# Start of the expert stage: first transpose in two halves, separate completion semaphores for row metadata, an earlier padding fill and one vector-engine wait dropped

A Trainium2 kernel in raw Bass, reviewed for correctness before it was run.

## The reference

~~~python
import numpy as np
import jax
import jax.numpy as jnp
def _softmax(x, axis=-1):
    return jax.nn.softmax(x, axis=axis)
def _gelu(x):
    return jax.nn.gelu(x, approximate=True)
def _silu(x):
    return jax.nn.silu(x)
def _sigmoid(x):
    return jax.nn.sigmoid(x)
def _layernorm(x, axis=-1, eps=1e-05):
    m = jnp.mean(x, axis=axis, keepdims=True)
    v = jnp.var(x, axis=axis, keepdims=True)
    return (x - m) / jnp.sqrt(v + eps)
def _scatter_add(tgt, idx, src, axis=0):
    return tgt.at[idx].add(src)
def _segment_sum(src, seg, n):
    return jax.ops.segment_sum(src, seg, n)
kernel_name = 'mk_lm_tower_d1_tok_ids1024_r4_ae537c'
def setup_inputs(seed: int=0):
    np.random.seed(seed)
    _w = jnp.asarray
    def _rec_inputs():
        import jax
        import jax.numpy as jnp
        _rk = jax.random.key(seed)
        x = jax.random.randint(jax.random.fold_in(_rk, 1), (2, 2048), 0, 64, jnp.int32)
        return x
    x = _rec_inputs()
    def _L0_tok_setup():
        import jax, jax.numpy as jnp
        import numpy as np
        N_FFT = 64
        HOP = 64
        NUM_FREQ = N_FFT // 2 + 1
        def _stft_mag(sig, window):
            L = sig.shape[1]
            pad = N_FFT // 2
            x = jnp.pad(sig, ((0, 0), (pad, pad)), mode='reflect')
            n_frames = 1 + L // HOP
            idx = jnp.arange(n_frames)[:, None] * HOP + jnp.arange(N_FFT)[None, :]
            frames = x[:, idx] * window
            spec = jnp.fft.rfft(frames, axis=-1)
            r, im = (spec.real, spec.imag)
            m2 = r * r + im * im
            mag = jnp.where(m2 == 0, 0.0, jnp.sqrt(jnp.where(m2 == 0, 1.0, m2)))
            return (mag, n_frames)
        def _linear_interp_last(feat, out_len):
            in_len = feat.shape[-1]
            coord = jnp.clip((jnp.arange(out_len) + 0.5) * (in_len / out_len) - 0.5, 0.0, in_len - 1.0)
            i0 = jnp.floor(coord).astype(jnp.int32)
            i1 = jnp.minimum(i0 + 1, in_len - 1)
            w = (coord - i0).astype(feat.dtype)
            return feat[..., i0] * (1.0 - w) + feat[..., i1] * w
        key = jax.random.key(seed)
        k0, k1, k2 = jax.random.split(key, 3)
        B, L, V, d_model = (2, 256, 64, 256)
        d_emb = int(d_model * 0.7)
        d_stft = d_model - d_emb
        input_ids = jax.random.randint(k0, (B, L), 0, V)
        emb_table = jax.random.normal(k1, (V, d_emb), jnp.float32) * 0.02
        proj_w = jax.random.normal(k2, (d_stft, V * NUM_FREQ), jnp.float32) * 0.02
        proj_b = jnp.zeros((d_stft,), jnp.float32)
        n = jnp.arange(N_FFT, dtype=jnp.float32)
        window = 0.5 * (1.0 - jnp.cos(2.0 * jnp.pi * n / N_FFT))
        return {'input_ids': input_ids, 'emb_table': emb_table, 'proj_w': proj_w, 'proj_b': proj_b, 'window': window}
    _L0_tok_all = _L0_tok_setup()
    _L0_tok_in = {k: v for k, v in _L0_tok_all.items() if k in ('emb_table', 'proj_w', 'proj_b', 'window')}
    del _L0_tok_all
    def _L0_attn_setup():
        import jax, jax.numpy as jnp
        import numpy as np
        H = 256
        W_CTX = 2
        def _local_attention(x, Wq, bq, Wk, bk, Wv, bv):
            B, S, Hd = x.shape
            Q = x @ Wq + bq
            K = x @ Wk + bk
            V = x @ Wv + bv
            w = W_CTX
            win = 2 * w + 1
            idx = jnp.arange(S)[:, None] + jnp.arange(-w, w + 1)[None, :]
            valid = (idx >= 0) & (idx < S)
            idx_c = jnp.clip(idx, 0, S - 1)
            Kw = K[:, idx_c]
            Vw = V[:, idx_c]
            scores = jnp.einsum('bsh,bswh->bsw', Q, Kw) / jnp.sqrt(jnp.float32(Hd))
            scores = jnp.where(valid[None], scores, -jnp.inf)
            probs = jax.nn.softmax(scores, axis=-1)
            return jnp.einsum('bsw,bswh->bsh', probs, Vw)
        key = jax.random.key(seed)
        ks = jax.random.split(key, 7)
        B, S = (4, 512)
        sd = 1.0 / np.sqrt(H)
        inp = {'sequence_output': jax.random.normal(ks[0], (B, S, H), dtype=jnp.float32), 'Wq': jax.random.uniform(ks[1], (H, H), jnp.float32, -sd, sd), 'bq': jax.random.uniform(ks[2], (H,), jnp.float32, -sd, sd), 'Wk': jax.random.uniform(ks[3], (H, H), jnp.float32, -sd, sd), 'bk': jax.random.uniform(ks[4], (H,), jnp.float32, -sd, sd), 'Wv': jax.random.uniform(ks[5], (H, H), jnp.float32, -sd, sd), 'bv': jax.random.uniform(ks[6], (H,), jnp.float32, -sd, sd)}
        return inp
    _L0_attn_all = _L0_attn_setup()
    _L0_attn_in = {k: v for k, v in _L0_attn_all.items() if k in ('Wq', 'bq', 'Wk', 'bk', 'Wv', 'bv')}
    del _L0_attn_all
    def _L0_ffn_setup():
        import math
        import jax, jax.numpy as jnp
        import numpy as np
        E = 8
        K = 2
        CF = 1.25
        D = 256
        F = 512
        B, S = (4, 512)
        key = jax.random.key(seed)
        ks = jax.random.split(key, 8)
        sd = 1.0 / math.sqrt(D)
        sf = 1.0 / math.sqrt(F)
        return {'x': jax.random.normal(ks[0], (B, S, D), jnp.float32), 'router_w': jax.random.normal(ks[1], (D, E), jnp.float32) * sd, 'router_b': jnp.zeros((E,), jnp.float32), 'w1': jax.random.normal(ks[2], (E, D, F), jnp.float32) * sd, 'b1': jax.random.normal(ks[3], (E, F), jnp.float32) * 0.01, 'w2': jax.random.normal(ks[4], (E, F, D), jnp.float32) * sf, 'b2': jax.random.normal(ks[5], (E, D), jnp.float32) * 0.01}
    _L0_ffn_all = _L0_ffn_setup()
    _L0_ffn_in = {k: v for k, v in _L0_ffn_all.items() if k in ('router_w', 'router_b', 'w1', 'b1', 'w2', 'b2')}
    del _L0_ffn_all
    return {'x': x, 'L0_tok_emb_table': _L0_tok_in['emb_table'], 'L0_tok_proj_w': _L0_tok_in['proj_w'], 'L0_tok_proj_b': _L0_tok_in['proj_b'], 'L0_tok_window': _L0_tok_in['window'], 'L0_attn_Wq': _L0_attn_in['Wq'], 'L0_attn_bq': _L0_attn_in['bq'], 'L0_attn_Wk': _L0_attn_in['Wk'], 'L0_attn_bk': _L0_attn_in['bk'], 'L0_attn_Wv': _L0_attn_in['Wv'], 'L0_attn_bv': _L0_attn_in['bv'], 'L0_ffn_router_w': _L0_ffn_in['router_w'], 'L0_ffn_router_b': _L0_ffn_in['router_b'], 'L0_ffn_w1': _L0_ffn_in['w1'], 'L0_ffn_b1': _L0_ffn_in['b1'], 'L0_ffn_w2': _L0_ffn_in['w2'], 'L0_ffn_b2': _L0_ffn_in['b2']}
def reference(x, L0_tok_emb_table, L0_tok_proj_w, L0_tok_proj_b, L0_tok_window, L0_attn_Wq, L0_attn_bq, L0_attn_Wk, L0_attn_bk, L0_attn_Wv, L0_attn_bv, L0_ffn_router_w, L0_ffn_router_b, L0_ffn_w1, L0_ffn_b1, L0_ffn_w2, L0_ffn_b2):
    import jax
    import jax.numpy as jnp
    def _L0_tok_ref(input_ids, emb_table, proj_w, proj_b, window):
        import jax, jax.numpy as jnp
        import numpy as np
        N_FFT = 64
        HOP = 64
        NUM_FREQ = N_FFT // 2 + 1
        def _stft_mag(sig, window):
            L = sig.shape[1]
            pad = N_FFT // 2
            x = jnp.pad(sig, ((0, 0), (pad, pad)), mode='reflect')
            n_frames = 1 + L // HOP
            idx = jnp.arange(n_frames)[:, None] * HOP + jnp.arange(N_FFT)[None, :]
            frames = x[:, idx] * window
            spec = jnp.fft.rfft(frames, axis=-1)
            r, im = (spec.real, spec.imag)
            m2 = r * r + im * im
            mag = jnp.where(m2 == 0, 0.0, jnp.sqrt(jnp.where(m2 == 0, 1.0, m2)))
            return (mag, n_frames)
        def _linear_interp_last(feat, out_len):
            in_len = feat.shape[-1]
            coord = jnp.clip((jnp.arange(out_len) + 0.5) * (in_len / out_len) - 0.5, 0.0, in_len - 1.0)
            i0 = jnp.floor(coord).astype(jnp.int32)
            i1 = jnp.minimum(i0 + 1, in_len - 1)
            w = (coord - i0).astype(feat.dtype)
            return feat[..., i0] * (1.0 - w) + feat[..., i1] * w
        B, L = input_ids.shape
        V = emb_table.shape[0]
        word_embeds = emb_table[input_ids]
        sig = jax.nn.one_hot(input_ids, V, dtype=jnp.float32)
        sig = jnp.transpose(sig, (0, 2, 1)).reshape(B * V, L)
        mag, T = _stft_mag(sig, window)
        feat = mag.reshape(B, V, T, NUM_FREQ).transpose(0, 3, 1, 2)
        feat = feat.reshape(B, NUM_FREQ * V, T)
        up = _linear_interp_last(feat, L)
        stft_feat = jnp.transpose(up, (0, 2, 1))
        stft_enc = stft_feat @ proj_w.T + proj_b
        return jnp.concatenate([word_embeds, stft_enc], axis=-1)
    def _L0_attn_ref(sequence_output, Wq, bq, Wk, bk, Wv, bv):
        import jax, jax.numpy as jnp
        import numpy as np
        H = 256
        W_CTX = 2
        def _local_attention(x, Wq, bq, Wk, bk, Wv, bv):
            B, S, Hd = x.shape
            Q = x @ Wq + bq
            K = x @ Wk + bk
            V = x @ Wv + bv
            w = W_CTX
            win = 2 * w + 1
            idx = jnp.arange(S)[:, None] + jnp.arange(-w, w + 1)[None, :]
            valid = (idx >= 0) & (idx < S)
            idx_c = jnp.clip(idx, 0, S - 1)
            Kw = K[:, idx_c]
            Vw = V[:, idx_c]
            scores = jnp.einsum('bsh,bswh->bsw', Q, Kw) / jnp.sqrt(jnp.float32(Hd))
            scores = jnp.where(valid[None], scores, -jnp.inf)
            probs = jax.nn.softmax(scores, axis=-1)
            return jnp.einsum('bsw,bswh->bsh', probs, Vw)
        return _local_attention(sequence_output, Wq, bq, Wk, bk, Wv, bv)
    def _L0_ffn_ref(x, router_w, router_b, w1, b1, w2, b2):
        import math
        import jax, jax.numpy as jnp
        import numpy as np
        E = 8
        K = 2
        CF = 1.25
        D = 256
        F = 512
        B, S = (4, 512)
        b, s, d = x.shape
        xf = x.reshape(-1, d)
        T = b * s
        A = T * K
        cap = max(1, int(math.ceil(CF * A / E)))
        logits = xf @ router_w + router_b
        probs = jax.nn.softmax(logits, axis=-1)
        topk_p, topk_i = jax.lax.top_k(probs, K)
        topk_p = topk_p / jnp.clip(topk_p.sum(-1, keepdims=True), 1e-09)
        a_tok = jnp.repeat(jnp.arange(T), K)
        a_exp = topk_i.reshape(-1)
        a_w = topk_p.reshape(-1)
        order = jnp.argsort(a_exp)
        se, st, sw = (a_exp[order], a_tok[order], a_w[order])
        counts = jnp.bincount(se, length=E)
        starts = jnp.cumsum(counts) - counts
        rank = jnp.arange(A) - starts[se]
        keep = rank < cap
        slot = jnp.where(keep, se * cap + rank, E * cap)
        buf = jnp.zeros((E * cap + 1, d), x.dtype).at[slot].set(xf[st])
        buf = buf[:-1].reshape(E, cap, d)
        h = jax.nn.gelu(jnp.einsum('ecd,edf->ecf', buf, w1) + b1[:, None, :], approximate=False)
        eo = jnp.einsum('ecf,efd->ecd', h, w2) + b2[:, None, :]
        eo_flat = jnp.concatenate([eo.reshape(E * cap, d), jnp.zeros((1, d), x.dtype)], axis=0)
        w = jnp.where(keep, sw, 0.0)[:, None]
        out = jnp.zeros_like(xf).at[st].add(eo_flat[slot] * w)
        return out.reshape(b, s, d)
    h = _L0_tok_ref(x, L0_tok_emb_table, L0_tok_proj_w, L0_tok_proj_b, L0_tok_window)
    h = h + _L0_attn_ref(_layernorm(h, axis=-1), L0_attn_Wq, L0_attn_bq, L0_attn_Wk, L0_attn_bk, L0_attn_Wv, L0_attn_bv)
    h = h + _L0_ffn_ref(_layernorm(h, axis=-1), L0_ffn_router_w, L0_ffn_router_b, L0_ffn_w1, L0_ffn_b1, L0_ffn_w2, L0_ffn_b2)
    return h
_drawn_inputs = setup_inputs
def setup_inputs(seed=0):
    import zlib
    import numpy as np
    out = dict(_drawn_inputs(seed))
    spreads = {'L0_tok_proj_b': (0.0, 0.1), 'L0_ffn_router_b': (0.0, 0.1)}
    factors = {'L0_attn_Wq': 8.0,
     'L0_attn_bq': 38.272,
     'L0_attn_Wk': 8.0,
     'L0_attn_bk': 64.0,
     'L0_ffn_b1': 8.0,
     'L0_ffn_b2': 7.482}
    for name, (base, spread) in spreads.items():
        noise = np.random.default_rng([zlib.crc32(name.encode()), seed]).standard_normal(out[name].shape)
        drawn = base * np.exp(spread * noise) if base else spread * noise
        out[name] = jnp.asarray(drawn.astype(out[name].dtype))
    for name, factor in factors.items():
        out[name] = (out[name] * factor).astype(out[name].dtype)
    return out
~~~

## The kernel before

This version passed the check below.

Parts that the change does not touch are left out, as marked.

~~~python
from contextlib import ExitStack
import numpy as np
import concourse.bass as bass
from concourse import mybir
ALU = mybir.AluOpType
ACT = mybir.ActivationFunctionType
AX = mybir.AxisListType
F32 = mybir.dt.float32
F16 = mybir.dt.float16
BF16 = mybir.dt.bfloat16
I32 = mybir.dt.int32
P = 128
B, L = 2, 2048
TOK = B * L
V, NF, FR = 64, 33, 33
H, DE = 256, 179
DS = H - DE
NFP = 17
KZ = V + FR + 1
GRP, NG = 512, TOK // 512
NT = TOK // P
TPG = GRP // P
WCTX = 2
WIN = GRP + 2 * WCTX
KEYS = P + 2 * WCTX
EVEN = KZ - 2
HW = WIN // 2
OW = H + 8 + 1
E, FF = 8, 512
CAP = 1280
ST = CAP // P
HS = ST // 2
HALF = HS * P
CH = HALF // 2
FT = FF // P
STAGES = 10
EXTRA = 384
XB = 3
GB = 4
HALVES = 2 * E
RING = 16
ROW = H + 16
META = E + 1
FAR = 32768.0
CHUNKS = ((0, 2), (2, 2), (4, 2), (6, 2))
TILES_AFTER = {1: (-1, 2), 2: (-1, 3), 4: (-1, 4), 5: (0, 0), 7: (0, 1)}
EPS = 1e-5
DFT_SCALE = 256.0
X_SCALE = 16.0
W_SCALE = 256.0
FRAMES_PER_BANK = 512 // (2 * NFP)
C_DFT = 0
C_IOTA = C_DFT + 4 * NFP
C_PART = C_IOTA + P
C_ID = C_PART + 1
C_TRI = C_ID + P
C_SUM = C_TRI + P
C_ROW97 = C_SUM + (NG // 2) ** 2
C_TOK = C_ROW97 + KZ
C_PREF = C_TOK + NT
C_BASE = C_PREF + E
C_LIM = C_BASE + E
C_DUMP = C_LIM + E
C_PAD = C_DUMP + 2 * NT
NCONST = C_PAD + ST
def wait(eng, sem, value):
    if isinstance(value, int) and value <= 0:
        return
    eng.wait_ge(sem, value)
def build(nc, ids_frames, ids_win, window, emb, proj_w, proj_b, wq, wk, wv, bqk, bv, wr, br,
          w1, b1, w2, b2, consts, frames_of, masks, out):
    with ExitStack() as ctx:
        def sb(name, shape, dt=F32):
            return ctx.enter_context(nc.sbuf_tensor(name, shape, dt))
        def sem(name):
            return ctx.enter_context(nc.semaphore(name))
        w1s = sb("w1s", [P, 2, E, 2, FF], F16)
        w2s = sb("w2s", [P, 2, E, FT, H], F16)
        b1s = sb("b1s", [P, E, FT])
        con = sb("con", [P, NCONST])
        slots = sb("slots", [P, 2, NT], I32)
# ... lines 82 to 95 left out
        def carve(region, at, parts, dims, dt=F32, first=0):
# ... lines 97 to 100 left out
            if dt != F32:
                ap = ap.bitcast(dt)
            if len(dims) > 1:
                names = [f"d{i}" for i in range(len(dims))]
                ap = ap.rearrange(f"p ({' '.join(names)}) -> p {' '.join(names)}",
                                  **{m: d for m, d in zip(names[1:], dims[1:])})
# ... lines 107 to 114 left out
        hc = reg_h[:, :].rearrange("p (t c) -> p t c", c=OW)
        hT = carve(reg_h, 0, P, [2, 2, FT, HALF], F16)
        y = carve(reg_h, 5120, P, [2, HS, H])
        gel = carve(reg_a, 0, P, [GB, CH])
        assert 7680 <= NT * OW and 6600 + NFP * B * FR <= NT * OW
        zall = carve(reg_z, 0, KZ, [NG, WIN])
        ids = carve(reg_z, NG * WIN, V, [NG, WIN], I32)
        x2w = carve(reg_z, NG * WIN, P, [RING, ROW])
        x2i = carve(reg_z, NG * WIN, P, [RING, ROW], I32)
        x2 = carve(reg_z, NG * WIN, P, [RING, 2 * ROW], F16)
        xT = carve(reg_z, 0, P, [XB, 4, HALF], F16)
        metaf = meta[:, :, :, :].bitcast(F32)
        assert XB * 4 * HALF // 2 <= NG * WIN
        stage = [carve(reg_w, 2 * FF * n, P, [2 * FF]) if n < 2 else
                 carve(reg_h, 2 * FF * (n - 2), P, [2 * FF]) for n in range(STAGES)]
        stage += stage[:2 * E - STAGES]
        mask = carve(reg_a, 0, P, [4, TPG, KEYS])
        used = 4 * TPG * KEYS
        def work(parts, dims, dt=F32):
            nonlocal used
            ap = carve(reg_a, used, parts, dims, dt)
            used += (int(np.prod(dims)) * (2 if dt in (F16, BF16) else 4) + 3) // 4
            return ap
        u = work(KZ, [2, WIN])
# ... lines 139 to 194 left out
        bank = [ctx.enter_context(nc.psum_tensor(f"bank{i}", [P, 512], F32)) for i in range(8)]
        bank_s = [bank[0], bank[1]]
        ranks = bank[1][:, 2 * KEYS:2 * KEYS + 8 * E]
        slot_rows = nc.dram_tensor("slot_rows", [E * CAP + 2 * TOK, ROW], F32, kind="Internal").ap()
        slot_x = slot_rows.bitcast(F16)
        inv_dram = nc.dram_tensor("inv_rows", [NG, WIN], F32, kind="Internal").ap()
        ld_con_first = sem("ld_con_first")
# ... lines 202 to 205 left out
        ld_b2 = sem("ld_b2")
        wd_chain, wd_ready, oh_ready = sem("wd_chain"), sem("wd_ready"), sem("oh_ready")
        dft_done, sq_done, m2_done, root_done, mag_done = (sem(n) for n in (
            "dft_done", "sq_done", "m2_done", "root_done", "mag_done"))
        enc_done, t_zero, t_chain, ta_centred = sem("enc_done"), sem("t_zero"), sem("t_chain"), sem("ta_centred")
        tcT_done, tcT_ready = sem("tcT_done"), sem("tcT_ready")
        m_done, m_ready, q_done, k_done, qk_copied, qk_ready = (sem(n) for n in (
            "m_done", "m_ready", "q_done", "k_done", "qk_copied", "qk_ready"))
        v_done, v_chain, tb_centred, b_done, b_ready = (sem(n) for n in (
            "v_done", "v_chain", "tb_centred", "b_done", "b_ready"))
        tvT_done, tvT_ready, lr_done, tabs_ready = (sem(n) for n in (
            "tvT_done", "tvT_ready", "lr_done", "tabs_ready"))
        z_ready, mz_done, zm_ready, zm_used, sd_ready, rinv_ready, inv_landed, one_landed = (sem(n) for n in (
            "z_ready", "mz_done", "zm_ready", "zm_used", "sd_ready", "rinv_ready", "inv_landed", "one_landed"))
        u_ready, g_done, g_ready, s_done, masked = (sem(n) for n in (
            "u_ready", "g_done", "g_ready", "s_done", "masked"))
        exp_done, rec_ready, probs_ready, ut_done, ut_ready, pt_done = (sem(n) for n in (
            "exp_done", "rec_ready", "probs_ready", "ut_done", "ut_ready", "pt_done"))
        prT_ready, mix_done, mix_ready, o_done, hc_ready = (sem(n) for n in (
            "prT_ready", "mix_done", "mix_ready", "o_done", "hc_ready"))
        stats_ready = sem("stats_ready")
        hout_ready, scaled, pair_hi, stage_free = (sem(n) for n in (
            "hout_ready", "scaled", "pair_hi", "stage_free"))
        var_chain, r_ready, x_hi, x_lo, rows_sent, fill_ready, filled = (sem(n) for n in (
            "var_chain", "r_ready", "x_hi", "x_lo", "rows_sent", "fill_ready", "filled"))
        rt_chain, logits_ready, exps_ready, counts_ready, ranks_done, ranks_read, slots_ready = (sem(n) for n in (
            "rt_chain", "logits_ready", "exps_ready", "counts_ready", "ranks_done", "ranks_read", "slots_ready"))
        l1_done, gelu_done, hi_ready, lo_ready = (sem(n) for n in (
            "l1_done", "gelu_done", "hi_ready", "lo_ready"))
        y_done, y_scaled, y_ready, b2_ready, misc_ready = (sem(n) for n in (
            "y_done", "y_scaled", "y_ready", "b2_ready", "misc_ready"))
        sent_low = [sem(f"sent_low{c}") for c in range(len(CHUNKS))]
        sent_high = [sem(f"sent_high{c}") for c in range(len(CHUNKS))]
        landed = [sem(f"landed{j}") for j in range(XB)]
        hout_sent = [sem(f"hout_sent{j}") for j in range(2)]
        scattered = [sem(f"scattered{j}") for j in range(2)]
        iota_f = con[:, C_IOTA:C_IOTA + P]
        part_f = con[:, C_PART:C_PART + 1]
        ident = con[:, C_ID:C_ID + P]
        def chunk_tiles(c):
            first, n = CHUNKS[c]
            return range(TPG * first, TPG * (first + n))
        def ended(g):
            return [c for c, (first, n) in enumerate(CHUNKS) if first + n - 1 == g]
        def chunk_of(n):
            return next(c for c in range(len(CHUNKS)) if n in chunk_tiles(c))
        def tiles_after(k, j):
            back, s = TILES_AFTER.get(j, (0, None))
            tiles = [(k + back, s)] if s is not None and k + back >= 0 else []
            if (k, j) == (HALVES - 1, 2 * FT - 1):
                tiles += [(k, s) for s in range(2, HS)]
            return tiles
        w1_v = w1.rearrange("e (k p) f -> p e k f", p=P)
        w2_v = w2.rearrange("e (k p) f -> p e k f", p=P)
        def load_stage(eng, n):
            src, k = ((w1_v, 2), (w2_v, FT))[n % 2]
            eng.dma_start(stage[n].rearrange("p (k c) -> p k c", k=k), src[:, n // 2, :, :]
                          ).then_inc(ld_stage[n % STAGES], 16)
        block = ctx.enter_context(nc.Block())
        chunks = [(c, min(FRAMES_PER_BANK, B * FR - c)) for c in range(0, B * FR, FRAMES_PER_BANK)]
        dft_bank = [bank[4], bank[5], bank[6], bank[7], bank[0]]
        @block.sync
        def _(sp):
            sp.dma_start(ids_f, ids_frames).then_inc(ld_ids, 16)
            sp.dma_start(win_s[:, :], window).then_inc(ld_ids, 16)
            sp.dma_start(con[:, 0:C_PART], consts[:, 0:C_PART]).then_inc(ld_con_first, 16)
            sp.dma_start(ids, ids_win.partition_broadcast(V)).then_inc(ld_win, 16)
            sp.dma_start(con[:, C_PART:NCONST], consts[:, C_PART:NCONST]).then_inc(ld_con, 16)
            sp.wait_ge(t_zero, 1)
# ... lines 275 to 294 left out
                load_stage(sp, n)
            sp.dma_start(inv_std[KZ - 1:KZ, :, :], frames_of[FR:FR + 1, 0:2, :]).then_inc(one_landed, 16)
            def send_inverse(half):
                sp.wait_ge(rinv_ready, half + 1)
                sp.dma_start(inv_dram[half * (NG // 2):(half + 1) * (NG // 2), :],
                             rinv.rearrange("p h w -> p (h w)")).then_inc(rows_sent, 16)
                sp.wait_ge(rows_sent, 16 * (half + 1))
            def spread_inverse(g):
                wait(sp, u_ready, g - 1)
                wait(sp, inv_landed, 32 * g)
                src = inv_dram[g:g + 1, :]
                sp.dma_start(inv_std[0:EVEN, g % 2, :], src.partition_broadcast(EVEN)).then_inc(inv_landed, 16)
                sp.dma_start(inv_std[EVEN:KZ - 1, g % 2, :], src).then_inc(inv_landed, 16)
            def send_residual(g):
                sp.wait_ge(hout_ready, (g + 1) * TPG)
                sp.dma_start(out[g * TPG:(g + 1) * TPG, :, :].rearrange("t p c -> p t c"),
                             hout[:, g % 2, :, :]).then_inc(hout_sent[g % 2], 16)
            def fill(first):
                sp.wait_ge(fill_ready, 2)
                for e in range(first, first + 2):
                    sp.dma_start(slot_rows[e * CAP:(e + 1) * CAP, :].rearrange("(p t) c -> p t c", p=P),
                                 x2w[:, 0:ST, :]).then_inc(filled, 16)
            send_inverse(0)
            spread_inverse(0)
            spread_inverse(1)
            send_inverse(1)
            fill(0)
            spread_inverse(2)
            fill(2)
            spread_inverse(3)
            fill(4)
            for g in range(NG):
                if 4 <= g + 3 < NG:
                    spread_inverse(g + 3)
                if g == 1:
                    fill(6)
                    sp.dma_start(out[NT:NT + ST, :, :].rearrange("t p c -> (t p) c").rearrange(
                        "(p t) c -> p t c", p=P), x2w[:, 0:ST, 0:H]).then_inc(filled, 16)
                send_residual(g)
            for j in range(2):
                sp.wait_ge(hout_sent[j], 8 * NG)
            sp.dma_start(b2s, b2.partition_broadcast(P)).then_inc(ld_b2, 16)
            for c in range(len(CHUNKS)):
                sp.wait_ge(sent_low[c], 16 * len(chunk_tiles(c)))
            for k in range(HALVES):
                if k == 2:
                    for c in range(len(CHUNKS)):
                        sp.wait_ge(sent_high[c], 16 * len(chunk_tiles(c)))
                wait(sp, l1_done, 8 * (k - XB + 1))
                sp.dma_start_transpose(out=xT[:, k % XB, :, :],
                                       in_=slot_x[k * HALF:(k + 1) * HALF, 0:2 * H]).then_inc(landed[k % XB], 16)
                sp.dma_start(meta[:, k, :, :],
                             slot_rows.bitcast(I32)[k * HALF:(k + 1) * HALF, H:H + META].rearrange(
                                 "(s p) c -> p s c", p=P)).then_inc(landed[k % XB], 16)
        @block.gpsimd
        def _(pool):
            nc.gpsimd.memset(ta[:, :, :], 0.0).then_inc(t_zero, 1)
            nc.gpsimd.memset(tb[:, :, :], 0.0).then_inc(t_zero, 1)
            nc.gpsimd.memset(sixteen[:, :], X_SCALE).then_inc(t_zero, 1)
            def pair_low(n):
                dst = (w1s, w2s)[n % 2]
                pool.wait_ge(pair_hi, n + 1)
                nc.gpsimd.tensor_tensor(dst[:, 1, n // 2, :, :].rearrange("p k c -> p (k c)"), stage[n],
                                        dst[:, 0, n // 2, :, :].rearrange("p k c -> p (k c)"),
                                        ALU.subtract).then_inc(stage_free, 1)
            for n in range(2 * E):
                pair_low(n)
            pool.wait_ge(filled, 16 * (E + 1))
            def send_rows(c, side, tiles=None):
                pool.wait_ge(slots_ready, c + 1)
                for n in tiles or chunk_tiles(c):
                    pool.wait_ge(x_lo, n + 1)
                    nc.gpsimd.indirect_dma_start(
                        out=slot_rows,
                        out_offset=bass.IndirectOffsetOnAxis(ap=slots[:, side, n:n + 1], axis=0),
                        in_=x2w[:, n % RING, :], in_offset=None).then_inc((sent_low, sent_high)[side][c], 16)
            for c in range(len(CHUNKS)):
                send_rows(c, 0)
                send_rows(c, 1)
            for j in range(2):
                pool.wait_ge(hout_sent[j], 8 * NG)
            for k in range(HALVES):
                pool.wait_ge(landed[k % XB], 32 * (k // XB + 1))
                for j in range(2):
                    wait(pool, scattered[j], 80 * (k // 2))
                for s in range(HS):
                    pool.wait_ge(y_ready, HS * k + s + 1)
                    nc.gpsimd.indirect_dma_start(
                        out=out.rearrange("t p c -> (t p) c"),
                        out_offset=bass.IndirectOffsetOnAxis(ap=meta[:, k, s, 0:1], axis=0),
                        in_=y[:, k % 2, s, :], in_offset=None, compute_op=ALU.add).then_inc(scattered[k % 2], 16)
            for j in range(2):
                pool.wait_ge(scattered[j], 80 * E)
        @block.scalar
        def _(act):
            act.wait_ge(t_zero, 3)
            nc.scalar.activation(warm[:, 0:1], sixteen[:, 0:1], ACT.Sqrt)
            def pair_high(n):
                act.wait_ge(ld_stage[n % STAGES], 16 * (n // STAGES + 1))
                nc.scalar.activation(stage[n], stage[n], ACT.Copy, scale=W_SCALE).then_inc(scaled, 1)
                act.wait_ge(scaled, n + 1)
                nc.scalar.activation((w1s, w2s)[n % 2][:, 0, n // 2, :, :].rearrange("p k c -> p (k c)"), stage[n],
                                     ACT.Copy).then_inc(pair_hi, 1)
            for c, (first, n) in enumerate(chunks):
                act.wait_ge(dft_done, c + 1)
                nc.scalar.activation(sq[:, first:first + n, :, :].rearrange("p f r j -> p (f r j)"),
                                     dft_bank[c][:, 0:n * 2 * NFP], ACT.Square).then_inc(sq_done, 1)
            act.wait_ge(m2_done, 2)
            nc.scalar.activation(root.rearrange("p f j -> p (f j)"), sq_floor, ACT.Sqrt,
                                 scale=1.0 / DFT_SCALE ** 2).then_inc(root_done, 1)
            pair_high(0)
            pair_high(1)
            act.wait_ge(m_done, 1)
            nc.scalar.activation(mall[:, :, :].rearrange("p b k -> p (b k)"), bank[5][0:KZ, 0:B * KZ],
                                 ACT.Copy).then_inc(m_ready, 1)
            pair_high(2)
            act.wait_ge(q_done, 1)
# ... lines 412 to 453 left out
            def rows_high(c, tiles):
                act.wait_ge(r_ready, c + 1)
                act.wait_ge(filled, 16 * (E + 1))
                for n in tiles:
                    if n >= RING:
                        old = chunk_of(n - RING)
                        act.wait_ge(sent_low[old], 16 * len(chunk_tiles(old)))
                        act.wait_ge(sent_high[old], 16 * len(chunk_tiles(old)))
                    nc.scalar.activation(x2[:, n % RING, 0:H], hc[:, n, 0:H], ACT.Copy,
                                         scale=r16[:, n:n + 1]).then_inc(x_hi, 1)
# ... lines 464 to 470 left out
            def route_exps(c):
                n = len(chunk_tiles(c))
                act.wait_ge(logits_ready, c + 1)
                nc.scalar.activation(ex[:, 0:n, :], lg[:, 0:n, :], ACT.Exp).then_inc(exps_ready, 1)
            def attend(g):
# ... lines 476 to 485 left out
                if not more:
                    for c in ended(g - 2):
                        rows_high(c, chunk_tiles(c)[6:])
                for t in range(TPG):
                    n = TPG * g + t
                    if more and t >= 2:
                        exps(g + 1, t)
                    act.wait_ge(o_done, n + 1)
                    nc.scalar.activation(hc[:, n, :], bank[6 + t % 2][:, 0:OW], ACT.Copy).then_inc(hc_ready, 1)
                    if more and t < 2:
                        exps(g + 1, t)
                if more:
                    for c in ended(g - 1):
                        rows_high(c, chunk_tiles(c)[0:1])
                    for c in ended(g - 2):
                        rows_high(c, chunk_tiles(c)[6:7])
                    copy_ut(g + 1)
                    for c in ended(g - 1):
                        rows_high(c, chunk_tiles(c)[1:3])
                    for c in ended(g - 2):
                        rows_high(c, chunk_tiles(c)[7:])
                    copy_prT(g + 1)
                if more2:
                    copy_g(g + 2)
                for c in ended(g - 1):
                    rows_high(c, chunk_tiles(c)[3:6])
            copy_g(0)
            pair_high(12)
            copy_ut(0)
            for t in range(TPG):
                exps(0, t)
            pair_high(13)
            copy_prT(0)
            copy_g(1)
            pair_high(14)
            pair_high(15)
            for g in range(NG):
                attend(g)
            last = len(CHUNKS) - 1
            rows_high(last, chunk_tiles(last)[0:4])
            route_exps(last)
            rows_high(last, chunk_tiles(last)[4:])
            residual_rows(NG - 1)
            def gelu(k, j):
                e, c, f = k // 2, j // FT, j % FT
                n = 8 * k + j
                act.wait_ge(l1_done, n + 1)
                wait(act, lo_ready, n - GB + 1)
                nc.scalar.activation(gel[:, n % GB, :], bank[n % 4][:, 0:CH], ACT.Gelu,
                                     bias=b1s[:, e, f:f + 1],
                                     scale=1.0 / (X_SCALE * W_SCALE)).then_inc(gelu_done, 1)
            def weighted(k, s):
                e, n = k // 2, HS * k + s
                if s == 0:
                    act.wait_ge(landed[k % XB], 32 * (k // XB + 1))
                    wait(act, scattered[k % 2], 80 * e)
                act.wait_ge(y_done, n + 1)
                nc.scalar.activation(y[:, k % 2, s, :], bank[4 + n % 4][:, 0:H], ACT.Copy,
                                     scale=metaf[:, k, s, 1 + e:2 + e]).then_inc(y_scaled, 1)
            act.wait_ge(ld_bias, 16)
            for k in range(HALVES):
                for j in range(2 * FT):
                    gelu(k, j)
                    for tile in tiles_after(k, j):
                        weighted(*tile)
        @block.vector
        def _(dve):
            chain = {}
            def then(ins, s):
                chain[id(s)] = chain.get(id(s), 0) + 1
                ins.then_inc(s, 1)
                dve.wait_ge(s, chain[id(s)])
            dve.wait_ge(ld_con_first, 16)
            dve.wait_ge(ld_ids, 32)
            wdf = wd.rearrange("p a b -> p (a b)")
            then(nc.vector.tensor_scalar(wdf, con[:, C_DFT:C_DFT + 4 * NFP], win_s[:, 0:1], DFT_SCALE,
                                         ALU.mult, ALU.mult), wd_chain)
            then(nc.vector.tensor_copy(wd_hi.rearrange("p a b -> p (a b)"), wdf), wd_chain)
            nc.vector.tensor_copy(wd16[0:V, :, :], wd_hi[0:V, :, :]).then_inc(wd_ready, 1)
            nc.vector.tensor_tensor(wd16[V:P, :, :], wd[V:P, :, :], wd_hi[V:P, :, :],
                                    ALU.subtract).then_inc(wd_ready, 1)
            for first, n in chunks:
                nc.vector.tensor_tensor(
                    onehot[:, first:first + n, :],
                    ids_f[:, first:first + n].unsqueeze(2).to_broadcast([P, n, V]),
                    con[:, C_IOTA:C_IOTA + V].unsqueeze(1).to_broadcast([P, n, V]),
                    ALU.is_equal).then_inc(oh_ready, 1)
            dve.wait_ge(ld_win, 16)
            dve.wait_ge(ld_con, 16)
# ... lines 575 to 585 left out
            nc.vector.tensor_copy(x2i[:, 0:ST, H], con[:, C_PAD:C_PAD + ST]).then_inc(fill_ready, 1)
            dve.wait_ge(sq_done, len(chunks))
            nc.vector.tensor_tensor(m2, sq[:, :, 0, :], sq[:, :, 1, :], ALU.add).then_inc(m2_done, 1)
            dve.wait_ge(m2_done, 1)
# ... lines 590 to 679 left out
            def deviation(c):
                tiles = chunk_tiles(c)
                dve.wait_ge(stats_ready, tiles[-1] + 1)
                at_ = slice(tiles[0], tiles[-1] + 1)
# ... lines 684 to 694 left out
                for turn in range(3):
# ... lines 696 to 700 left out
                    if turn < 2:
                        step_ = var_step(stt(r, hv, 1.5, r, ALU.add, ALU.mult))
                    else:
                        stt(out_r, hv, 1.5, r, ALU.add, ALU.mult).then_inc(r_ready, 1)
                dve.wait_ge(r_ready, c + 1)
# ... lines 706 to 709 left out
            def first_choice(c):
                tiles = chunk_tiles(c)
                n, at_ = len(tiles), slice(tiles[0], tiles[-1] + 1)
                l, c_ = lg[:, 0:n, :], c1[:, 0:n, :]
                dve.wait_ge(rt_chain, rt_steps[0]) if rt_steps[0] else None
                done = step(stt(l, hc[:, at_, H:H + E], 1.0 / X_SCALE,
                                r16[:, at_].unsqueeze(2).to_broadcast([P, n, E]), ALU.mult, ALU.mult))
# ... lines 717 to 729 left out
            def second_choice(c):
                tiles = chunk_tiles(c)
                n, at_ = len(tiles), slice(tiles[0], tiles[-1] + 1)
                p_, c_ = p2[:, 0:n, :], c2[:, 0:n, :]
                a, b = oh[:, 0, 0:n, :], oh[:, 1, 0:n, :]
# ... lines 735 to 749 left out
            def row_weights(c):
                tiles = chunk_tiles(c)
                n = len(tiles)
                a, b = oh[:, 0, 0:n, :], oh[:, 1, 0:n, :]
                dve.wait_ge(rt_chain, rt_steps[0])
# ... lines 755 to 761 left out
                if tiles[0] >= RING:
                    for old in sorted({chunk_of(m - RING) for m in tiles}):
                        dve.wait_ge(sent_low[old], 16 * len(chunk_tiles(old)))
                        dve.wait_ge(sent_high[old], 16 * len(chunk_tiles(old)))
                to = tiles[0] % RING
                step(copy(x2i[:, to:to + n, H], con[:, C_TOK + tiles[0]:C_TOK + tiles[0] + n]))
# ... lines 768 to 770 left out
            def places(c):
                tiles = chunk_tiles(c)
                n, at_ = len(tiles), slice(tiles[0], tiles[-1] + 1)
                rank = ranks[:, 0:n * E].rearrange("p (t e) -> p t e", e=E)
                f, w_ = far[:, 0:n, :], cell[:, 0:n, :]
# ... lines 776 to 790 left out
                dve.wait_ge(slots_ready, c + 1)
                if c + 1 < len(CHUNKS):
                    done = step(red(newly, counts[:, at_, :].rearrange("p t e -> p e t"), AX.X, ALU.add))
                    dve.wait_ge(rt_chain, done)
# ... lines 795 to 804 left out
            def attend(g):
# ... lines 806 to 812 left out
                for c in ended(g - 2):
                    rows_low(c, chunk_tiles(c)[4:6])
                spreads(g, range(2))
                if more:
                    probs(g + 1)
                spreads(g, range(2, TPG))
                for c in ended(g - 1):
                    row_weights(c)
                    rows_low(c, chunk_tiles(c)[:4])
                    places(c)
                for c in ended(g - 2):
                    rows_low(c, chunk_tiles(c)[6:])
                for c in ended(g):
                    deviation(c)
                    first_choice(c)
            normed(0)
            dve.wait_ge(lr_done, 1)
            for n, dst in enumerate((ta, tb)):
                nc.vector.tensor_copy(dst[:, :, H:H + E],
                                      bank[3][0:KZ, n * B * E:(n + 1) * B * E].rearrange(
                                          "p (b e) -> p b e", b=B)).then_inc(tabs_ready, 1)
            invert(1)
            dve.wait_ge(ld_mask, 16)
            scores(0)
            normed(1)
            probs(0)
            for g in range(NG):
                attend(g)
            last = len(CHUNKS) - 1
            second_choice(last)
            row_weights(last)
            rows_low(last, chunk_tiles(last)[:2])
            places(last)
            rows_low(last, chunk_tiles(last)[2:])
            dve.wait_ge(ld_b2, 16)
            ts(b2s, b2s, X_SCALE * W_SCALE, None, ALU.mult).then_inc(b2_ready, 1)
            def pair(k, j):
                c, f = j // FT, j % FT
                n = 8 * k + j
                if n == 0:
                    dve.wait_ge(sent_high[last], 16 * len(chunk_tiles(last)))
                if j == 0:
                    wait(dve, y_done, HS * (k - 1))
                dve.wait_ge(gelu_done, n + 1)
                cols = slice(c * CH, (c + 1) * CH)
                ts(hT[:, k % 2, 0, f, cols], gel[:, n % GB, :], X_SCALE, None, ALU.mult).then_inc(hi_ready, 1)
                dve.wait_ge(hi_ready, n + 1)
                stt(hT[:, k % 2, 1, f, cols], gel[:, n % GB, :], X_SCALE, hT[:, k % 2, 0, f, cols],
                    ALU.mult, ALU.subtract).then_inc(lo_ready, 1)
            def biased(k, s):
                e = k // 2
                dve.wait_ge(y_scaled, HS * k + s + 1)
                stt(y[:, k % 2, s, :], b2s[:, e, :], metaf[:, k, s, 1 + e:2 + e], y[:, k % 2, s, :],
                    ALU.mult, ALU.add).then_inc(y_ready, 1)
            dve.wait_ge(b2_ready, 1)
            for k in range(HALVES):
                for j in range(2 * FT):
                    pair(k, j)
                    for tile in tiles_after(k, j):
                        biased(*tile)
        @block.tensor
        def _(pe):
            mm = nc.tensor.matmul
            pe.wait_ge(wd_ready, 2)
            for c, (first, n) in enumerate(chunks):
                pe.wait_ge(oh_ready, c + 1)
                for f in range(n):
                    for par in range(2):
                        last = mm(dft_bank[c][64 * par:64 * par + 64, f * 2 * NFP:(f + 1) * 2 * NFP],
                                  onehot[:, first + f, :], wd16[:, par, :], start=True, stop=True)
                last.then_inc(dft_done, 1)
            pe.wait_ge(mag_done, 1)
            pe.wait_ge(ld_pw, 32)
            for b in range(B):
                for j in range(NFP):
                    kk = P if j < NFP - 1 else V
                    last = mm(bank[1][V:V + FR, b * DS:(b + 1) * DS], mag[0:kk, j, b * FR:(b + 1) * FR],
                              pw[0:kk, j, :], start=(j == 0), stop=(j == NFP - 1))
# ... lines 891 to 1017 left out
            def rank(c):
                tiles = chunk_tiles(c)
                n = len(tiles)
                first, groups = CHUNKS[c]
                pe.wait_ge(counts_ready, c + 1)
                pe.wait_ge(misc_ready, 5)
                pe.wait_ge(masked, TPG * min(first + groups + 2, NG))
                cells = counts[:, tiles[0]:tiles[-1] + 1, :]
                mm(ranks[:, 0:n * E], tri_b[:, :], cells.rearrange("p t e -> p (t e)"), start=True, stop=False)
                if c:
                    mm(ranks[:, 0:n * E].rearrange("p (t e) -> p t e", e=E), ones_b[:, :],
                       before_b[:, :].unsqueeze(1).to_broadcast([P, n, E]), start=False, stop=False)
                for t in range(n - 1):
                    mm(ranks[:, (t + 1) * E:n * E].rearrange("p (t e) -> p t e", e=E), ones_b[:, :],
                       cells[:, t:t + 1, :].to_broadcast([P, n - 1 - t, E]), start=False, stop=False)
                mm(ranks[:, 0:n * E].rearrange("p (t e) -> p t e", e=E), ones_b[0:1, :],
                   base_b[0:1, :].unsqueeze(1).to_broadcast([1, n, E]), start=False, stop=True).then_inc(ranks_done, 1)
            def attend(g):
                more, more2 = g + 1 < NG, g + 2 < NG
                mix(g)
                if more:
                    scores(g + 1)
                residual(g)
                for c in ended(g - 1):
                    rank(c)
                if more:
                    turn_u(g + 1)
                    turn_probs(g + 1)
                if more2:
                    table_times_u(g + 2)
            table_times_u(0)
            scores(0)
            turn_u(0)
            turn_probs(0)
            table_times_u(1)
            for g in range(NG):
                attend(g)
            rank(len(CHUNKS) - 1)
            def layer1(k, j):
                e, c, f = k // 2, j // FT, j % FT
                n = 8 * k + j
                if j == 0:
                    pe.wait_ge(landed[k % XB], 32 * (k // XB + 1))
                wait(pe, gelu_done, n - 3)
                for kt in range(2):
                    for wp, xp in ((0, 0), (0, 1), (1, 0)):
                        last = mm(bank[n % 4][:, 0:CH], w1s[:, wp, e, kt, f * P:(f + 1) * P],
                                  xT[:, k % XB, 2 * xp + kt, c * CH:(c + 1) * CH],
                                  start=(kt == 0 and wp == 0 and xp == 0), stop=(kt == 1 and wp == 1))
                last.then_inc(l1_done, 1)
            def layer2(k, s):
                e, n = k // 2, HS * k + s
                pe.wait_ge(lo_ready, 8 * k + (FT if (s + 1) * P <= CH else 2 * FT))
                wait(pe, y_scaled, n - 3)
                for f in range(FT):
                    for hp, wp in ((0, 0), (0, 1), (1, 0)):
                        last = mm(bank[4 + n % 4][:, 0:H], hT[:, k % 2, hp, f, s * P:(s + 1) * P],
                                  w2s[:, wp, e, f, :],
                                  start=(f == 0 and hp == 0 and wp == 0), stop=(f == FT - 1 and hp == 1))
                last.then_inc(y_done, 1)
            pe.wait_ge(stage_free, 2 * E)
            for k in range(HALVES):
                for j in range(2 * FT):
                    layer1(k, j)
                    for tile in tiles_after(k, j):
                        layer2(*tile)
def constants():
    con = np.zeros((P, NCONST), np.float32)
    n = np.arange(V)
    dft = np.zeros((V, 2, 2, NFP), np.float64)
    for par in range(2):
        for j in range(NFP):
            f = 2 * j + par
            if f < NF:
                turn = (f * n) % V
                dft[:, par, 0, j] = np.cos(2 * np.pi * turn / V)
                dft[:, par, 1, j] = np.where(turn % (V // 2) == 0, 0.0, -np.sin(2 * np.pi * turn / V))
                dft[:, par, 0, j] = np.where(turn % (V // 2) == V // 4, 0.0, dft[:, par, 0, j])
    con[:, C_DFT:C_DFT + 4 * NFP] = np.tile(dft.reshape(V, -1), (2, 1))
# ... lines 1097 to 1132 left out
def kernel(**inputs):
# ... lines 1134 to 1139 left out
    ids_frames = np.ascontiguousarray(
        np.tile(np.stack([padded[:, f * V:f * V + V] for f in range(FR)], 1).reshape(B * FR, V).T, (2, 1)))
# ... lines 1142 to 1145 left out
    bqk = np.ascontiguousarray(np.stack([a["L0_attn_bq"].reshape(2, P), a["L0_attn_bk"].reshape(2, P)]
                                        ).transpose(2, 0, 1))
    b1 = np.ascontiguousarray(a["L0_ffn_b1"].reshape(E, FT, P).transpose(2, 0, 1))
    con, frames_of, masks = constants()
    arrays = {
        "ids_frames": ids_frames, "ids_win": ids_win, "window": np.tile(a["L0_tok_window"].reshape(V, 1), (2, 1)),
# ... lines 1152 to 1158 left out
    aps = [nc.dram_tensor(name, v.shape, mybir.dt.from_np(v.dtype), kind="ExternalInput").ap()
           for name, v in arrays.items()]
    out = nc.dram_tensor("out", (NT + ST, P, H), F32, kind="ExternalOutput").ap()
# ... lines 1162 to 1165 left out
~~~

## The change

The change shortens the gap between the row scatter and the first expert matmul. The first transposed load is split so that TensorE can start on columns `0:CH` while the rest is still arriving. The metadata load gets its own semaphores, so the matmuls no longer wait for words that only the weighting and the scatter use. The last padding fill moves one group earlier, and VectorE no longer waits for the final high-side scatter before its first expert pair.

~~~diff
--- before.py
+++ after.py
@@ -236,8 +236,10 @@
             "y_done", "y_scaled", "y_ready", "b2_ready", "misc_ready"))
         sent_low = [sem(f"sent_low{c}") for c in range(len(CHUNKS))]
         sent_high = [sem(f"sent_high{c}") for c in range(len(CHUNKS))]
         landed = [sem(f"landed{j}") for j in range(XB)]
+        meta_landed = [sem(f"meta_landed{j}") for j in range(XB)]
+        first_landed = sem("first_landed")
         hout_sent = [sem(f"hout_sent{j}") for j in range(2)]
         scattered = [sem(f"scattered{j}") for j in range(2)]
         iota_f = con[:, C_IOTA:C_IOTA + P]
         part_f = con[:, C_PART:C_PART + 1]
@@ -325,9 +327,9 @@
             fill(4)
             for g in range(NG):
                 if 4 <= g + 3 < NG:
                     spread_inverse(g + 3)
-                if g == 1:
+                if g == 0:
                     fill(6)
                     sp.dma_start(out[NT:NT + ST, :, :].rearrange("t p c -> (t p) c").rearrange(
                         "(p t) c -> p t c", p=P), x2w[:, 0:ST, 0:H]).then_inc(filled, 16)
                 send_residual(g)
@@ -340,13 +342,18 @@
                 if k == 2:
                     for c in range(len(CHUNKS)):
                         sp.wait_ge(sent_high[c], 16 * len(chunk_tiles(c)))
                 wait(sp, l1_done, 8 * (k - XB + 1))
-                sp.dma_start_transpose(out=xT[:, k % XB, :, :],
-                                       in_=slot_x[k * HALF:(k + 1) * HALF, 0:2 * H]).then_inc(landed[k % XB], 16)
+                if k == 0:
+                    sp.dma_start_transpose(out=xT[:, 0, :, 0:CH], in_=slot_x[0:CH, 0:2 * H]).then_inc(first_landed, 16)
+                    sp.dma_start_transpose(out=xT[:, 0, :, CH:HALF],
+                                           in_=slot_x[CH:HALF, 0:2 * H]).then_inc(landed[0], 16)
+                else:
+                    sp.dma_start_transpose(out=xT[:, k % XB, :, :],
+                                           in_=slot_x[k * HALF:(k + 1) * HALF, 0:2 * H]).then_inc(landed[k % XB], 16)
                 sp.dma_start(meta[:, k, :, :],
                              slot_rows.bitcast(I32)[k * HALF:(k + 1) * HALF, H:H + META].rearrange(
-                                 "(s p) c -> p s c", p=P)).then_inc(landed[k % XB], 16)
+                                 "(s p) c -> p s c", p=P)).then_inc(meta_landed[k % XB], 16)
         @block.gpsimd
         def _(pool):
             nc.gpsimd.memset(ta[:, :, :], 0.0).then_inc(t_zero, 1)
             nc.gpsimd.memset(tb[:, :, :], 0.0).then_inc(t_zero, 1)
@@ -373,9 +380,9 @@
                 send_rows(c, 1)
             for j in range(2):
                 pool.wait_ge(hout_sent[j], 8 * NG)
             for k in range(HALVES):
-                pool.wait_ge(landed[k % XB], 32 * (k // XB + 1))
+                pool.wait_ge(meta_landed[k % XB], 16 * (k // XB + 1))
                 for j in range(2):
                     wait(pool, scattered[j], 80 * (k // 2))
                 for s in range(HS):
                     pool.wait_ge(y_ready, HS * k + s + 1)
@@ -536,9 +543,9 @@
                                      scale=1.0 / (X_SCALE * W_SCALE)).then_inc(gelu_done, 1)
             def weighted(k, s):
                 e, n = k // 2, HS * k + s
                 if s == 0:
-                    act.wait_ge(landed[k % XB], 32 * (k // XB + 1))
+                    act.wait_ge(meta_landed[k % XB], 16 * (k // XB + 1))
                     wait(act, scattered[k % 2], 80 * e)
                 act.wait_ge(y_done, n + 1)
                 nc.scalar.activation(y[:, k % 2, s, :], bank[4 + n % 4][:, 0:H], ACT.Copy,
                                      scale=metaf[:, k, s, 1 + e:2 + e]).then_inc(y_scaled, 1)
@@ -848,10 +855,8 @@
             ts(b2s, b2s, X_SCALE * W_SCALE, None, ALU.mult).then_inc(b2_ready, 1)
             def pair(k, j):
                 c, f = j // FT, j % FT
                 n = 8 * k + j
-                if n == 0:
-                    dve.wait_ge(sent_high[last], 16 * len(chunk_tiles(last)))
                 if j == 0:
                     wait(dve, y_done, HS * (k - 1))
                 dve.wait_ge(gelu_done, n + 1)
                 cols = slice(c * CH, (c + 1) * CH)
@@ -1055,10 +1060,12 @@
             rank(len(CHUNKS) - 1)
             def layer1(k, j):
                 e, c, f = k // 2, j // FT, j % FT
                 n = 8 * k + j
-                if j == 0:
-                    pe.wait_ge(landed[k % XB], 32 * (k // XB + 1))
+                if k == 0 and j == 0:
+                    pe.wait_ge(first_landed, 16)
+                if j == (0 if k else FT):
+                    pe.wait_ge(landed[k % XB], 16 * (k // XB + 1))
                 wait(pe, gelu_done, n - 3)
                 for kt in range(2):
                     for wp, xp in ((0, 0), (0, 1), (1, 0)):
                         last = mm(bank[n % 4][:, 0:CH], w1s[:, wp, e, kt, f * P:(f + 1) * P],
~~~

## The check

The check is the build for the chip, then a run in the instruction-level simulator with its race detector on. The run must end, and the outputs must be finite and agree with the reference within bounds. The ways it can end:

A. it passes
B. a data race: two accesses to the same memory (SBUF, PSUM or DRAM) that nothing orders, a PSUM bank conflict among them
C. a semaphore race: a wait that different increments can meet, or an increment or clear that is not ordered with a wait and can change what the wait sees
D. deadlock or hang: instructions wait on each other for ever, whether the build finds the cycle, the simulator stops, or the run times out
E. NaN or inf turns up in an output or on the way
F. wrong values: finite, but they differ from the reference by more than the check allows
G. a read of memory that was never written or still holds another tile's data, or an access out of bounds
H. the build refuses the kernel: no space, an operand or instruction that the hardware rules do not allow, or a check of the builder such as low-precision accumulation
I. the chip stops the program with an error

## The review, before the run

Sizes: `HALF` = 640, `CH` = 320, `FT` = 4, `HS` = 5, `XB` = 3, `HALVES` = 16.

**Split transpose: safe.** The two loads write `xT[:, 0, :, 0:CH]` and `xT[:, 0, :, CH:HALF]`, which are disjoint.
- `layer1(0, j)` reads columns 0:320 for j < 4 after `first_landed` ≥ 16. It reads 320:640 from j = 4 on after `landed[0]` ≥ 16.
- 320 rows is a multiple of 16, and the second half starts 640 bytes in, which is 32-byte aligned.
- Both transposes are issued from SP, so they are one stream. The strided destination is a small build risk.

**`landed` counts: safe.** Each k adds 16 and PE waits for `16 * (k // XB + 1)`. The k = 3 load on `landed[0]` is issued after `l1_done` ≥ 8. That needs `layer1(0, 4)`, so PE has already seen k = 0's 16.

**Padding fill at g == 0: safe.** `fill` waits only for `fill_ready`. The total on `filled` is still 16·9, and the row writers wait for all of it.

**Dropped `sent_high[last]` wait: apparently safe.**
- The high-side scatter reads `x2w` and `slots`. `hT`, `gel` and `y` lie in `reg_h` and `reg_a`.
- `xT` takes 3840 words, below `x2w`'s start at 4128.
- ACT's old reads of `hc` precede `gelu_done`, which `pair` still waits for.
- SP still waits for `sent_high` before k = 2.

**PSUM: safe.** `layer1` reuses banks 0–3. `first_landed` follows `sent_low`, which follows `slots_ready`, so `ranks` in bank 1 has been read. Banks 4–7 are reached through `lo_ready`.

**`meta_landed`: least trust.** Metadata loads k and k+3 share one semaphore. Each adds 16, and ACT and Pool wait for `16 * (k // XB + 1)`. For k = 0 that is ≥ 16, which load 3 alone could supply unless load 0 is known to have landed before load 3 is issued.

Before load 3, SP waits only for `wait(sp, l1_done, 8 * (k - XB + 1))`, that is `l1_done` ≥ 8. In the old version PE waited for 32 on `landed[0]`, transpose and metadata together, so `l1_done` ≥ 8 proved that metadata 0 was in. PE now waits for the transposes only.

The other paths do not restore this order:
- `layer1(0, 7)` waits for `gelu_done` ≥ 4, so ACT has passed `gelu(0, 3)`.
- ACT's metadata wait sits in `weighted(0, 0)`, which `TILES_AFTER` places after `gelu(0, 5)`.
- `layer2(0, 0)` waits for `y_scaled` ≥ −3, which is no wait.
- Pool's wait gates nothing that SP needs.

So SP can issue load 3 with load 0 formally still outstanding. Issue from one queue does not order completions. The Trainium skill's "DMA: Bandwidth & Descriptors" page says that two DMAs in flight on one semaphore can satisfy a count meant for the first, and asks for one semaphore per in-flight slot.

The pattern repeats. `l1_done` ≥ 8(k+1) reaches only `gelu(k, 3)`, and the wait for metadata k comes after `gelu(k, 5)`.

`meta` has a separate slice per k, so no buffer is overwritten. In simulated time load 0 should land early, so wrong values are unlikely; the fault is one of ordering. The surrounding code avoids it elsewhere: `spread_inverse` has SP wait for `inv_landed` at `32 * g` before issuing more on that semaphore, and the scatters have one semaphore per chunk and side. A pass would require the detector to treat completions on SP's queue as ordered.

Semaphore count grows by four, which should fit. No new cycle of waits appears, because SP issues k = 0's metadata without waiting for anything that needs it. Arithmetic is unchanged.

A 0.23, B 0.06, C 0.64, D 0.01, E 0.01, F 0.01, G 0.01, H 0.02, I 0.01.

Forecast: C.

## The result

The version failed with a semaphore race.

~~~text
SemaphoreRace: SP (I-181) increments semaphore 213:meta_landed0 from 16 to 32 and is not ordered after Pool (I-523)'s wait for it >= 16, which can be met by SP (I-170) (incremented it to 16) and also by this update: on hardware the wait may pass after either.
~~~

## The repair

A later version passed the same check. Against the failing version:

~~~diff
--- before.py
+++ after.py
@@ -344,18 +344,19 @@
                         sp.wait_ge(sent_high[c], 16 * len(chunk_tiles(c)))
                 wait(sp, l1_done, 8 * (k - XB + 1))
                 if k == 0:
                     sp.dma_start_transpose(out=xT[:, 0, :, 0:CH], in_=slot_x[0:CH, 0:2 * H]).then_inc(first_landed, 16)
                     sp.dma_start_transpose(out=xT[:, 0, :, CH:HALF],
                                            in_=slot_x[CH:HALF, 0:2 * H]).then_inc(landed[0], 16)
                 else:
                     sp.dma_start_transpose(out=xT[:, k % XB, :, :],
                                            in_=slot_x[k * HALF:(k + 1) * HALF, 0:2 * H]).then_inc(landed[k % XB], 16)
+                wait(sp, meta_landed[k % XB], 16 * (k // XB))
                 sp.dma_start(meta[:, k, :, :],
                              slot_rows.bitcast(I32)[k * HALF:(k + 1) * HALF, H:H + META].rearrange(
                                  "(s p) c -> p s c", p=P)).then_inc(meta_landed[k % XB], 16)
         @block.gpsimd
         def _(pool):
             nc.gpsimd.memset(ta[:, :, :], 0.0).then_inc(t_zero, 1)
             nc.gpsimd.memset(tb[:, :, :], 0.0).then_inc(t_zero, 1)
             nc.gpsimd.memset(sixteen[:, :], X_SCALE).then_inc(t_zero, 1)
             def pair_low(n):
~~~

## Why

The change gave the metadata loads their own semaphores. `meta_landed[k % XB]` has three members, so loads k and k+3 share one, and each adds 16. ACT and Pool wait with `meta_landed[k % XB], 16 * (k // XB + 1)`.

The tool's message fits trips k = 0 and k = 3. `meta_landed0` is incremented at k = 0, 3, 6 and so on. The update "from 16 to 32" is therefore the second of these, k = 3. The only Pool wait on it for 16 is k = 0, since k = 1 and k = 2 wait on other members.

Before load 3 SP waits for `l1_done` ≥ 8 * (3 − 3 + 1) = 8. Eight `layer1` tiles prove that PE passed `first_landed` ≥ 16 and `landed[0]` ≥ 16. Both belong to transposes.

Nothing on that path waits for metadata 0:
- `layer1(0, 7)` needs `gelu_done` ≥ 4, while ACT's metadata wait comes in `weighted(0, 0)`, after `gelu(0, 5)`.
- Pool's wait stands before its first accumulating scatter, and nothing SP needs before load 3 comes after it.

Load 3 could therefore be issued with load 0 outstanding, and its increments could meet the wait meant for load 0. That is the tool's statement that the wait "can be met by SP (I-170) (incremented it to 16) and also by this update".

The earlier version was ordered through a shared count. Transpose and metadata both added to `landed`, and PE waited for `32 * (k // XB + 1)` before `layer1(k, 0)`. So `l1_done` ≥ 8 implied that `landed[0]` had reached 32 from the k = 0 pair. Pool's wait was no better ordered before load 3 than it is now. It was safe because load 3 could not be issued until the awaited value had been reached.

The repair is one line, `wait(sp, meta_landed[k % XB], 16 * (k // XB))`, placed before the metadata load. For k < 3 the value is 0 and the helper returns without emitting a wait. For k = 3 SP waits for 16, so load 0 has landed in full before load 3 can add anything. A consumer that sees 16 or more then knows that metadata 0 is in, however late it looks. The same holds for every later k.

This cures the ordering and does not merely quiet the check: each increment is issued only after the previous total on its semaphore is reached. It cannot lock, because SP waits only for loads it has already issued.

The rest of the change is untouched in the version that passed: the split transpose with `first_landed`, the PE waits, the fill at `g == 0`, and the dropped `sent_high[last]` wait. None of these made the check fail.

The message names only Pool's wait. By the code, ACT's wait in `weighted` had the same exposure, and so did later trips up to loads 12 and 15. No run shows whether the tool would have reported them. The message says I-170 brought the count to 16 and I-181 took it on to 32, so the simulated loads came in the intended order. The fault is the missing guarantee, and no wrong value was shown.

## On a chip

It could do harm. The Trainium skill's "DMA: Bandwidth & Descriptors" page says that completion is not FIFO per issuing engine and that two DMAs in flight on one semaphore can satisfy a count early, so Pool could scatter with row indices, and ACT scale with weights, that have not landed. By the code, load 0 would have to stay outstanding until eight `layer1` tiles finish and load 3 is issued, so it should be rare; no chip run is shown.

## The review in hindsight

The review named the cause and the letter. The deciding step was to ask what `l1_done` ≥ 8 still proves after the split: "PE now waits for the transposes only." It then followed other paths that might restore the order. `layer1(0, 7)` reaches only `gelu(0, 3)`, ACT's wait comes after `gelu(0, 5)`, and "Pool's wait gates nothing that SP needs", which holds up to load 3. The last is the wait the tool reported.

It also pointed at `spread_inverse`, where SP waits for the earlier total before issuing more on the same semaphore. The repair has that form.

Its safe verdicts on the split transpose, the `landed` counts, the fill at `g == 0` and the dropped `sent_high[last]` wait were borne out, since all four stayed in the version that passed. No real flaw shows.

## What to carry to other kernels

When a completion moves off a shared semaphore onto its own, list every wait the old count stood behind, including those that ordered the issuer's next load indirectly. For each semaphore reused round a ring, check, wherever a wait counts increment n without increment n+1, that the issuer of increment n+1 has, by some chain of waits, seen the full total after increment n. Separate destination slices do not help, because the race is over the count. If no chain exists, let the issuer wait for the earlier total before it issues the next DMA. This orders the count; a destination that is reused needs its own check.
